# A change to a kernel

A Trainium2 kernel in Tile for eight cores. Each change is traced through the code before it is run; then its result is given, and at the end why.

## The inputs

From the reference program:

~~~python
kernel_name = 'mk_seq_postln_d1_jaxref_r4_d491ce'
~~~

The reference program's inputs, by name, type and shape, before any split over the cores:

~~~text
L0_attn_x: bfloat16 [2, 2048, 256]
L0_attn_Wq_w: bfloat16 [256, 256]
L0_attn_Wq_b: bfloat16 [256]
L0_attn_Wk_w: bfloat16 [256, 256]
L0_attn_Wk_b: bfloat16 [256]
L0_attn_Wv_w: bfloat16 [256, 256]
L0_attn_Wv_b: bfloat16 [256]
L0_attn_convq_w: bfloat16 [256, 256, 3]
L0_attn_convq_b: bfloat16 [256]
L0_attn_convk_w: bfloat16 [256, 256, 3]
L0_attn_convk_b: bfloat16 [256]
L0_attn_qproj_w: bfloat16 [256, 512]
L0_attn_qproj_b: bfloat16 [256]
L0_attn_kproj_w: bfloat16 [256, 512]
L0_attn_kproj_b: bfloat16 [256]
L0_attn_tau1_w: bfloat16 [512, 1, 3]
L0_attn_tau1_b: bfloat16 [512]
L0_attn_tau2_w: bfloat16 [16, 512, 1]
L0_attn_tau2_b: bfloat16 [16]
L0_attn_del1_w: bfloat16 [512, 1, 3]
L0_attn_del1_b: bfloat16 [512]
L0_attn_del2_w: bfloat16 [16, 512, 1]
L0_attn_del2_b: bfloat16 [16]
L0_attn_out_w: bfloat16 [256, 256]
L0_attn_out_b: bfloat16 [256]
L0_ffn_weight: bfloat16 [256, 256]
L0_ffn_bias: bfloat16 [256]
L0_ffn_delta_w: bfloat16 [256, 8]
L0_ffn_delta_act: bfloat16 [1]
~~~

## The kernel

This version passes the check below.

~~~python
from concourse import mybir
import concourse.bass as bass
f32 = mybir.dt.float32
bf16 = mybir.dt.bfloat16
i32 = mybir.dt.int32
ACT = mybir.ActivationFunctionType
ALU = mybir.AluOpType
AX = mybir.AxisListType
L, D = 2048, 256
GROUPS = [list(range(8))]
UQ = 256
NU = 16
def input_shard_spec():
    h = ("core_b", "hbm")
    p = "L0_attn_"
    return {
        p + "x": ("core_a", None, None),
        p + "Wv_w": (h, None),
        p + "qproj_w": (h, None),
        p + "qproj_b": (h,),
        p + "kproj_w": (h, None),
        p + "kproj_b": (h,),
    }
def kernel(tc, ins, outs):
    nc = tc.nc
    I = {k.replace("L0_attn_", "").replace("L0_ffn_", "f_"): v for k, v in ins.items()}
    out = outs[0]
    x = I["x"]
    pid = nc.partition_id()
    a_ = nc.snap(pid // 4)
    g_ = nc.snap(pid % 4)
    dr = nc.dram_tensor("gates", [8, 32, 512], bf16)
    with tc.tile_pool(name="sb", bufs=1) as sb, tc.tile_pool(
        name="wk", bufs=2
    ) as wk, tc.tile_pool(name="ps", bufs=1, space=bass.MemoryType.PSUM) as ps:
        def psA(shape, dt=f32):
            return ps.tile(shape, dt, name="psA", tag="A", bufs=2)
        def psB(shape, dt=f32):
            return ps.tile(shape, dt, name="psB", tag="B", bufs=3)
        def psO(shape, dt=f32):
            return ps.tile(shape, dt, name="psO", tag="O", bufs=1)
        wd = sb.tile([128, 2, 2, 6], bf16, name="wd")
        for k, n in enumerate(("tau1_w", "del1_w")):
            (nc.sync, nc.scalar)[k].dma_start(
                out=wd[:, k], in_=I[n].rearrange("(cc p par) one j -> p cc (par one j)", cc=2, p=128)
            )
        x_sb = sb.tile([128, 16, 256], bf16, name="x_sb")
        for q, e in enumerate((nc.sync, nc.scalar, nc.sync, nc.scalar)):
            e.dma_start(
                out=x_sb[:, 4 * q : 4 * q + 4, :],
                in_=x[0, 512 * q : 512 * q + 512, :].rearrange("(n p) c -> p n c", p=128),
            )
        C_sb, W_sb = {}, {}
        P_sb = sb.tile([128, 512], bf16, name="P_sb")
        for n, e in (("k", nc.sync), ("q", nc.scalar)):
            C_sb[n] = sb.tile([128, 2, 768], bf16, name="C_" + n)
            e.dma_start(
                out=C_sb[n][:], in_=I["conv%s_w" % n].rearrange("(oc p) i j -> p oc (i j)", p=128)
            )
        for n in ("k", "q"):
            W_sb[n] = sb.tile([128, 2, 256], bf16, name="W_" + n)
            nc.sync.dma_start(
                out=W_sb[n][:], in_=I["W%s_w" % n].rearrange("(ic p) c -> p ic c", p=128)
            )
        ident = sb.tile([128, 128], bf16, name="ident")
        zero = sb.tile([128, 512], bf16, name="zero")
        nc.vector.memset(ident[:], 1.0)
        nc.vector.memset(zero[:], 0.0)
        nc.gpsimd.affine_select(
            out=ident[:], in_=ident[:], compare_op=ALU.is_equal, fill=0.0, base=0,
            pattern=[[-1, 128]], channel_multiplier=1,
        )
        nc.gpsimd.dma_start(out=P_sb[64:128, :], in_=I["kproj_w"][:, :])
        nc.gpsimd.dma_start(out=P_sb[0:64, :], in_=I["qproj_w"][:, :])
        b1 = sb.tile([128, 8], bf16, name="b1")
        for k, n in enumerate(("tau1_b", "del1_b")):
            nc.sync.dma_start(
                out=b1[:, 4 * k : 4 * k + 4].rearrange("p (cc par) -> p cc par", cc=2),
                in_=I[n].rearrange("(cc p par) -> p cc par", cc=2, p=128),
            )
        Wt2 = sb.tile([32, 512], bf16, name="Wt2")
        nc.gpsimd.dma_start(out=Wt2[0:16, :], in_=I["tau2_w"].rearrange("h c one -> h (c one)"))
        nc.gpsimd.dma_start(out=Wt2[16:32, :], in_=I["del2_w"].rearrange("h c one -> h (c one)"))
        b2 = sb.tile([32, 1], bf16, name="b2")
        nc.gpsimd.dma_start(out=b2[0:16, :], in_=I["tau2_b"].rearrange("(h one) -> h one", one=1))
        nc.gpsimd.dma_start(out=b2[16:32, :], in_=I["del2_b"].rearrange("(h one) -> h one", one=1))
        bqk = {}
        for n, e in (("k", nc.gpsimd), ("q", nc.sync)):
            t = sb.tile([128, 2, 2], bf16, name="bb_" + n)
            e.dma_start(out=t[:, 0, :], in_=I["W%s_b" % n].rearrange("(ic p) -> p ic", p=128))
            e.dma_start(out=t[:, 1, :], in_=I["conv%s_b" % n].rearrange("(ic p) -> p ic", p=128))
            pb = sb.tile([128, 1], bf16, name="pb_" + n)
            for half in range(2):
                e.dma_start(
                    out=pb[64 * half : 64 * half + 64, :],
                    in_=I["%sproj_b" % n].rearrange("(h one) -> h one", one=1),
                )
            bqk[n] = (t, pb)
        Wv_sb = sb.tile([64, 256], bf16, name="Wv_sb")
        nc.sync.dma_start(out=Wv_sb[:], in_=I["Wv_w"][:, :])
        ow_sb = sb.tile([128, 2, 256], bf16, name="ow_sb")
        fw_sb = sb.tile([128, 2, 256], bf16, name="fw_sb")
        dw_sb = sb.tile([128, 2, 8], bf16, name="dw_sb")
        da_sb = sb.tile([128, 1], bf16, name="da_sb")
        ob_sb = sb.tile([128, 256], bf16, name="ob_sb")
        fb_sb = sb.tile([128, 256], bf16, name="fb_sb")
        bv_sb = sb.tile([128, 2], bf16, name="bv_sb")
        xr = sb.tile([128, 4, 256], bf16, name="xr")
        def late_loads():
            nc.sync.dma_start(out=ow_sb[:], in_=I["out_w"].rearrange("(oc p) c -> p oc c", p=128))
            nc.sync.dma_start(out=fw_sb[:], in_=I["f_weight"].rearrange("(oc p) c -> p oc c", p=128))
            nc.sync.dma_start(out=dw_sb[:], in_=I["f_delta_w"].rearrange("(oc p) c -> p oc c", p=128))
            nc.sync.dma_start(
                out=da_sb[:], in_=I["f_delta_act"].rearrange("(a b) -> a b", a=1).to_broadcast([128, 1])
            )
            nc.sync.dma_start(
                out=ob_sb[:], in_=I["out_b"].rearrange("(a b) -> a b", a=1).to_broadcast([128, 256])
            )
            nc.sync.dma_start(
                out=fb_sb[:], in_=I["f_bias"].rearrange("(a b) -> a b", a=1).to_broadcast([128, 256])
            )
            nc.sync.dma_start(out=bv_sb[:], in_=I["Wv_b"].rearrange("(r p) -> p r", p=128))
            nc.sync.dma_start(
                out=xr[:],
                in_=x.rearrange("one (qb g p) c -> (one g) p qb c", g=4, p=128)[bass.ds(g_, 1)].rearrange(
                    "one p qb c -> (one p) qb c"
                ),
            )
        E = mybir.EngineType
        with tc.manual_schedule(engines={E.PE, E.Activation, E.DVE, E.Pool}):
            warm = psO([128, 512])
            def dummies(n, t, first=True):
                for _ in range(n):
                    nc.tensor.matmul(
                        t[:, 256:512], lhsT=zero[:, 0:128], rhs=zero[:, 0:256],
                        start=first, stop=True, skip_group_check=True,
                    )
            gdum = sb.tile([1, 1], bf16, name="gdum")
            nc.scalar.activation(gdum[:], zero[0:1, 0:1], ACT.Gelu)
            dummies(14, warm)
            xT = sb.tile([128, 2, 2052], bf16, name="xT")
            nc.vector.memset(xT[:, :, 0:2], 0.0)
            nc.vector.memset(xT[:, :, 2050:2052], 0.0)
            QX = sb.tile([128, 2, 2048], bf16, name="QX")
            KX = sb.tile([128, 2, 2048], bf16, name="KX")
            scl = sb.tile([32, 1], f32, name="scl")
            nc.vector.memset(scl[:], 0.5)
            nc.vector.memset(scl[0:16, :], 0.125)
            W2T = sb.tile([128, 8, 128], bf16, name="W2T")
            nc.vector.memset(W2T[:], 0.0)
            cb = {n: sb.tile([128, 1], f32, name="cb_" + n) for n in "qk"}
            for n in "qk":
                nc.vector.memset(cb[n][:], 0.0)
            for b in (32, 96):
                nc.vector.memset(cb["q"][b : b + 16], 1.0)
                nc.vector.memset(cb["q"][b : b + 1], 0.0)
                nc.vector.memset(cb["k"][b : b + 1], 1.0)
            b1f = sb.tile([128, 8], f32, name="b1f")
            nc.gpsimd.tensor_copy(b1f[:], b1[:])
            b2h = sb.tile([32, 1], f32, name="b2h")
            nc.gpsimd.tensor_scalar(b2h[:], b2[:], 0.5, None, op0=ALU.mult)
            sel = sb.tile([128, 4, 2, 2, 128], bf16, name="sel")
            nc.gpsimd.memset(sel[:], 0.0)
            selD = sb.tile([128, 2, 128], bf16, name="selD")
            nc.gpsimd.memset(selD[:], 0.0)
            dl = sb.tile([128, 2, 512], bf16, name="dl")
            nc.gpsimd.memset(dl[:], 0.0)
            mneg = [sb.tile([128, 2, 128], bf16, name="mneg%d" % i) for i in range(2)]
            for t in mneg:
                nc.gpsimd.memset(t[:], 0.0)
            mhalf = sb.tile([128, 1], f32, name="mhalf")
            nc.gpsimd.memset(mhalf[:], -0.5)
            selN = sb.tile([128, 34], bf16, name="selN")
            nc.gpsimd.memset(selN[:], 0.0)
            VX = sb.tile([128, 16, 4, 32], bf16, name="VX")
            nc.gpsimd.memset(VX[:], 1.0)
            for q4 in range(4):
                hh = q4 // 2
                rows = slice(32 * q4, 32 * q4 + 32)
                for c0, w, off in ((16 * hh, 16, 0), (32 + hh, 1, 16)):
                    nc.gpsimd.affine_select(
                        out=selN[rows, c0 : c0 + w], in_=selN[rows, c0 : c0 + w],
                        compare_op=ALU.not_equal, fill=1.0, base=-off,
                        pattern=[[-1, w]], channel_multiplier=1,
                    )
            dg = sb.tile([128, 18, 128], bf16, name="dg")
            wdf = sb.tile([128, 24], f32, name="wdf")
            nc.vector.tensor_copy(wdf[:], wd[:].rearrange("p a b c -> p (a b c)"))
            def diag(i0, i1):
                for i in range(i0, i1):
                    nc.vector.tensor_scalar(dg[:, i, :], ident[:], wdf[:, i : i + 1], None, op0=ALU.mult)
            diag(0, 9)
            for g4 in range(4):
                pt = psB([128, 2, 512], bf16)
                for n in range(4):
                    for cc in range(2):
                        nc.tensor.transpose(
                            pt[:, cc, 128 * n : 128 * n + 128],
                            x_sb[:, 4 * g4 + n, 128 * cc : 128 * cc + 128],
                            ident[:],
                        )
                dst = xT[:, :, 2 + 512 * g4 : 2 + 512 * g4 + 512]
                dummies(2, warm)
                if g4 % 2:
                    nc.scalar.copy(dst, pt[:])
                else:
                    nc.vector.tensor_copy(dst, pt[:])
                    diag(9 if g4 == 0 else 14, 14 if g4 == 0 else 18)
            xo = sb.tile([128, 2, 514], bf16, name="xo")
            nc.vector.tensor_copy(xo[:], xT[:, :, bass.ds(g_ * 512 + 1, 514)])
            gl = sb.tile([128, 8, 512], bf16, name="gl")
            pg = psO([128, 512])
            def conv_pe(i):
                pd = psA([128, 512])
                for j in range(3):
                    nc.tensor.matmul(
                        pd[:], lhsT=dg[:, 3 * i + j, :], rhs=xo[:, (i // 2) % 2, j : j + 512],
                        start=(j == 0), stop=(j == 2),
                    )
                return pd
            def conv_ew(i, e):
                acc = sb.tile([128, 512], f32, name="acc%d" % i)
                cc = (i // 2) % 2
                e.tensor_scalar(acc[:], xo[:, cc, 0:512], wdf[:, 3 * i : 3 * i + 1], None, op0=ALU.mult)
                for j in (1, 2):
                    e.scalar_tensor_tensor(
                        acc[:], xo[:, cc, j : j + 512], wdf[:, 3 * i + j : 3 * i + j + 1], acc[:],
                        op0=ALU.mult, op1=ALU.add,
                    )
                return acc
            def gelu(i, t):
                nc.scalar.activation(gl[:, i, :], t[:], ACT.Gelu, bias=b1f[:, i : i + 1])
            def w2(i, first, last):
                nc.tensor.matmul(pg[:], lhsT=W2T[:, i, :], rhs=gl[:, i, :], start=first, stop=last)
            c6 = conv_ew(6, nc.vector)
            PT = sb.tile([128, 4, 128], bf16, name="PT")
            ptP = psB([128, 4, 128], bf16)
            ptW = psB([128, 4, 32], bf16)
            Bh = sb.tile([128, 2, 2, 3, 64], bf16, name="Bh")
            Bl = sb.tile([128, 2, 2, 3, 64], bf16, name="Bl")
            def foldB(ic):
                pb_ = psB([128, 2, 3, 64])
                for qk, n in enumerate(("q", "k")):
                    hs = slice(64 * qk, 64 * qk + 64)
                    for j in range(3):
                        for oc in range(2):
                            nc.tensor.matmul(
                                pb_[:, qk, j, :],
                                lhsT=C_sb[n][:, oc, ic * 384 + j : ic * 384 + 384 : 3],
                                rhs=PT[:, 2 + oc, hs],
                                start=(oc == 0), stop=(oc == 1 and j != 1),
                            )
                        if j == 1:
                            nc.tensor.matmul(
                                pb_[:, qk, j, :], lhsT=ident[:], rhs=PT[:, ic, hs], start=False, stop=True
                            )
                nc.vector.tensor_copy(Bh[:, ic], pb_[:])
                nc.vector.tensor_tensor(Bl[:, ic], pb_[:], Bh[:, ic], op=ALU.subtract)
            Ah = sb.tile([128, 2, 2, 3, 64], bf16, name="Ah")
            Al = sb.tile([128, 2, 2, 3, 64], bf16, name="Al")
            def foldA(cc):
                pa_ = psB([128, 2, 192])
                for qk, n in enumerate(("q", "k")):
                    k = 0
                    for ic in range(2):
                        for bt in (Bh, Bl):
                            nc.tensor.matmul(
                                pa_[:, qk, :], lhsT=W_sb[n][:, ic, 128 * cc : 128 * cc + 128],
                                rhs=bt[:, ic, qk].rearrange("p j h -> p (j h)"),
                                start=(k == 0), stop=(k == 3),
                            )
                            k += 1
                nc.scalar.copy(Ah[:, cc].rearrange("p a j h -> p a (j h)"), pa_[:])
                nc.vector.tensor_tensor(
                    Al[:, cc].rearrange("p a j h -> p a (j h)"), pa_[:],
                    Ah[:, cc].rearrange("p a j h -> p a (j h)"), op=ALU.subtract,
                )
            gelu(0, conv_pe(0))
            gelu(1, conv_pe(1))
            for k in range(4):
                nc.tensor.transpose(ptP[:, k, :], P_sb[:, 128 * k : 128 * k + 128], ident[:])
            nc.scalar.copy(PT[:], ptP[:])
            gelu(2, conv_pe(2))
            foldB(0)
            c7 = conv_ew(7, nc.vector)
            gelu(3, conv_pe(3))
            for i in range(4):
                cc, par = i // 2, i % 2
                nc.tensor.transpose(
                    ptW[:, i, :], Wt2[:, cc * 256 + par : cc * 256 + 256 : 2], ident[0:32, 0:32]
                )
            nc.scalar.copy(W2T[:, 0:4, 0:16], ptW[:, :, 0:16])
            nc.scalar.copy(W2T[:, 4:8, 16:32], ptW[:, :, 16:32])
            foldB(1)
            gelu(6, c6)
            gelu(4, conv_pe(4))
            gelu(5, conv_pe(5))
            gelu(7, c7)
            for k, i in enumerate((0, 1, 2, 3, 6, 4, 5, 7)):
                w2(i, k == 0, k == 7)
            tg = sb.tile([32, 512], f32, name="tg")
            nc.scalar.activation(tg[:], pg[0:32, :], ACT.Tanh, bias=b2h[:], scale=0.5)
            td = sb.tile([32, 512], bf16, name="td")
            nc.vector.tensor_scalar(td[:], tg[:], scl[:], scl[:], op0=ALU.mult, op1=ALU.add)
            with tc.collective(replica_groups=GROUPS, shared_outs=[dr[:]], sems=1) as cc_:
                (recv,) = cc_.sems
                inc = cc_.remote_dma_broadcast_einops(dr[:], td[:], remote_sem=recv, repeat="R p f -> S R p f")
                cc_.wait_inc(recv, inc, acquire=[dr[:]])
            tb = sb.tile([128, 4, 256], bf16, name="tb")
            def tbload(c, half, e):
                src = dr[bass.ds(a_ * 4 + c, 1), bass.ds(g_ * 4, 4), 256 * half : 256 * half + 256]
                e.dma_start(
                    out=tb[64 * half : 64 * half + 64, c, :],
                    in_=src.rearrange("one h t -> (one h) t").unsqueeze(1).to_broadcast([4, 16, 256]),
                )
            for half, e in ((0, nc.sync), (1, nc.gpsimd)):
                tbload(0, half, e)
                src = dr.rearrange("(a pr hf) h t -> a hf pr h t", a=2, hf=2)[
                    bass.ds(a_, 1), half, :, bass.ds(g_ * 4 + 16, 4), :
                ]
                e.dma_start(
                    out=dl[64 * half : 64 * half + 4], in_=src.rearrange("one pr h t -> (one h) pr t")
                )
            for c in range(1, 4):
                for half in range(2):
                    tbload(c, half, nc.sync)
            foldA(0)
            foldA(1)
            for s, r0 in ((2, 0), (2, 16), (3, 48), (0, 0), (0, 48), (1, 16)):
                nc.vector.tensor_copy(
                    sel[:, s].rearrange("q a p (hh r) -> q (a p) hh r", hh=2)[:, :, :, r0 : r0 + 16],
                    ident[:].rearrange("q (ap hh d) -> q ap hh d", hh=2, d=16),
                )
            nc.vector.tensor_tensor(
                selD[:].rearrange("q p (hh r) -> q (p hh) r", hh=2)[:, :, 33], ident[:, 0:4], ident[:, 64:68],
                op=ALU.add,
            )
            btot, bed = {}, {}
            nbed = sb.tile([128, 1], f32, name="nbed")
            def biases(n):
                qk = "qk".index(n)
                bt_, pbias = bqk[n]
                pbz = psB([128, 4])
                for j in range(3):
                    k = 0
                    for ic in range(2):
                        for bt in (Bh, Bl):
                            for half in range(2):
                                nc.tensor.matmul(
                                    pbz[64 * half : 64 * half + 64, j : j + 1], lhsT=bt[:, ic, qk, j, :],
                                    rhs=bt_[:, 0, ic : ic + 1], start=(k == 0), stop=(k == 3),
                                )
                            k += 1
                for oc in range(2):
                    for half in range(2):
                        nc.tensor.matmul(
                            pbz[64 * half : 64 * half + 64, 3:4], lhsT=PT[:, 2 + oc, 64 * qk : 64 * qk + 64],
                            rhs=bt_[:, 1, oc : oc + 1], start=(oc == 0), stop=(oc == 1),
                        )
                bc = sb.tile([128, 5], f32, name="bc_" + n)
                nc.vector.tensor_copy(bc[:, 0:4], pbz[:])
                nc.vector.tensor_copy(bc[:, 4:5], pbias[:])
                tot = sb.tile([128, 1], f32, name="btot_" + n)
                nc.vector.tensor_reduce(tot[:], bc[:], axis=AX.X, op=ALU.add)
                btot[n], bed[n] = tot, bc
                if n == "k":
                    nc.gpsimd.tensor_scalar(nbed[:], bc[:, 2:3], -1.0, None, op0=ALU.mult)
            hi = {"k": sb.tile([128, 2, 512], bf16, name="hi_k"), "q": sb.tile([128, 4, 256], bf16, name="hi_q")}
            lo = {"k": sb.tile([128, 2, 512], bf16, name="lo_k"), "q": sb.tile([128, 4, 256], bf16, name="lo_q")}
            qp = sb.tile([128, 4, 256], f32, name="qp")
            qf = sb.tile([128, 4, 256], f32, name="qf")
            def project(n, c, pool):
                qk = "qk".index(n)
                w = 512 if n == "k" else 256
                pp = pool([128, w])
                k = 0
                for cc in range(2):
                    for at in (Ah, Al):
                        for j in range(3):
                            for half in range(2):
                                t0 = 2 * w * c + w * half + j + 1
                                nc.tensor.matmul(
                                    pp[64 * half : 64 * half + 64, :], lhsT=at[:, cc, qk, j, :],
                                    rhs=xT[:, cc, t0 : t0 + w], start=(k == 0), stop=(k == 11),
                                )
                            k += 1
                        yield pp
                if c == 0:
                    nc.vector.tensor_tensor(pp[0:64, 0:1], pp[0:64, 0:1], bed[n][0:64, 0:1], op=ALU.subtract)
                elif n == "k":
                    nc.scalar.activation(
                        pp[64:128, w - 1 : w], pp[64:128, w - 1 : w], ACT.Identity, bias=nbed[64:128, :]
                    )
                elif c == 3:
                    nc.vector.tensor_tensor(
                        pp[64:128, w - 1 : w], pp[64:128, w - 1 : w], bed[n][64:128, 2:3], op=ALU.subtract
                    )
                if n == "k":
                    nc.scalar.activation(hi["k"][:, c], pp[:], ACT.Identity, bias=btot["k"][:])
                    yield pp
                    nc.vector.scalar_tensor_tensor(
                        lo["k"][:, c], pp[:], btot["k"][:], hi["k"][:, c], op0=ALU.add, op1=ALU.subtract
                    )
                else:
                    nc.scalar.activation(qp[:, c], pp[:], ACT.Identity, bias=btot["q"][:])
            def krep(pair, p, half_ev, halves=(0, 1)):
                pk = {half: psB([128, 512]) for half in halves}
                for m, (w, t) in enumerate(((sel[:, 2, :, p, :], hi["k"]), (None, dl), (sel[:, 3, :, p, :], lo["k"]))):
                    for half in halves:
                        hb = slice(64 * half, 64 * half + 64)
                        nc.tensor.matmul(
                            pk[half][:],
                            lhsT=selD[hb, p, :] if w is None else w[hb, half, :], rhs=t[hb, pair],
                            start=(m == 0), stop=(m == 2),
                        )
                for half in halves:
                    dst = KX[:, p, 1024 * pair + 512 * half : 1024 * pair + 512 * half + 512]
                    src = pk[half][:]
                    if half == half_ev:
                        nc.vector.tensor_scalar(dst, src, cb["k"][:], None, op0=ALU.add)
                    else:
                        nc.scalar.activation(dst, src, ACT.Identity, bias=cb["k"][:])
            def qsplit(c, e, src=None):
                e.tensor_tensor(qf[:, c], qp[:, c], tb[:, c], op=ALU.mult)
                (nc.scalar.copy if e is nc.vector else e.tensor_copy)(hi["q"][:, c], qf[:, c])
                e.tensor_tensor(lo["q"][:, c], qf[:, c], hi["q"][:, c], op=ALU.subtract)
            def qrep(c, ps_=(0, 1)):
                for p in ps_:
                    pq = psB([128, 2, 256])
                    for half in range(2):
                        for m, t in enumerate((hi, lo)):
                            nc.tensor.matmul(
                                pq[:, half], lhsT=sel[:, m, half, p, :], rhs=t["q"][:, c],
                                start=(m == 0), stop=(m == 1),
                            )
                    nc.scalar.activation(
                        QX[:, p, 512 * c : 512 * c + 512].rearrange("q (a b) -> q a b", a=2), pq[:],
                        ACT.Identity, bias=cb["q"][:],
                    )
            def drain(g):
                for _ in g:
                    pass
            biases("k")
            biases("q")
            drain(project("q", 0, psA))
            k0 = project("k", 0, psA)
            for _ in range(4):
                next(k0)
            qsplit(0, nc.vector)
            next(k0)
            drain(k0)
            k1 = project("k", 1, psO)
            next(k1)
            qrep(0, (0,))
            krep(0, 0, 1)
            nc.scalar.activation(gdum[:], zero[0:1, 0:1], ACT.Exp)
            next(k1)
            late_loads()
            WvT = sb.tile([128, 2, 64], bf16, name="WvT")
            def wvt():
                pt = psB([128, 2, 64], bf16)
                for cc in range(2):
                    nc.tensor.transpose(pt[:, cc, :], Wv_sb[:, 128 * cc : 128 * cc + 128], ident[0:64, 0:64])
                nc.scalar.copy(WvT[:], pt[:])
            def vproj(hf):
                pv = psB([128, 8, 64])
                for n in range(8):
                    for cc in range(2):
                        t0 = 2 + 128 * (8 * hf + n)
                        nc.tensor.matmul(
                            pv[:, n, :], lhsT=xT[:, cc, t0 : t0 + 128], rhs=WvT[:, cc, :],
                            start=(cc == 0), stop=(cc == 1),
                        )
                nc.scalar.copy(
                    VX[:, 8 * hf : 8 * hf + 8, :, 0:16], pv[:].rearrange("p n (h d) -> p n h d", h=4)
                )
            owT = sb.tile([128, 2, 256], bf16, name="owT")
            def owt(ch):
                pt = psB([128, 2, 128], bf16)
                for oc in range(2):
                    nc.tensor.transpose(pt[:, oc, :], ow_sb[:, oc, 128 * ch : 128 * ch + 128], ident[:])
                nc.scalar.copy(owT[:, ch, :].rearrange("p (a b) -> p a b", a=2), pt[:])
            obf = sb.tile([128, 256], f32, name="obf")
            xres = sb.tile([128, 4, 256], f32, name="xres")
            def resid():
                pob = psB([128, 256])
                for r in range(2):
                    nc.tensor.matmul(
                        pob[:], lhsT=bv_sb[:, r : r + 1].to_broadcast([128, 128]), rhs=owT[:, r, :],
                        start=(r == 0), stop=(r == 1),
                    )
                nc.scalar.copy(obf[:], pob[:])
                nc.gpsimd.tensor_tensor(obf[:], obf[:], ob_sb[:], op=ALU.add)
                for qb in range(4):
                    nc.gpsimd.tensor_tensor(xres[:, qb], xr[:, qb], obf[:], op=ALU.add)
            sca = sb.tile([128, 17], f32, name="sca")
            scb = sb.tile([128, 17], f32, name="scb")
            rscb = sb.tile([128, 17], f32, name="rscb")
            wmul = sb.tile([128, 16], f32, name="wmul")
            fwf = sb.tile([128, 512], f32, name="fwf")
            def scales():
                nc.scalar.activation(sca[:, 0:16].rearrange("p (a b) -> p a b", a=2), dw_sb[:], ACT.Tanh, scale=4.0)
                nc.scalar.activation(sca[:, 16:17], da_sb[:], ACT.Tanh, scale=4.0)
                nc.scalar.activation(scb[:], sca[:], ACT.Exp, scale=0.34657359027997264)
                nc.scalar.activation(rscb[:], sca[:], ACT.Exp, scale=-0.34657359027997264)
                nc.gpsimd.tensor_scalar(wmul[:], scb[:, 0:16], scb[:, 16:17], None, op0=ALU.mult)
                nc.gpsimd.tensor_scalar(rsc4[:], rscb[:, 16:17], 4.0, None, op0=ALU.mult)
                nc.gpsimd.tensor_copy(fwf[:], fw_sb[:].rearrange("p a b -> p (a b)"))
            rsc4 = sb.tile([128, 1], f32, name="rsc4")
            def quantise(dst, src, nb, inv_extra, mul_extra, e, sfx, pre=None, e2=None):
                am = wk.tile([128, nb], f32, name="am" + sfx)
                s3 = src.rearrange("p (b k) -> p b k", k=32)
                nc.vector.tensor_reduce(am[:], s3, axis=AX.X, op=ALU.max, apply_absolute_value=True)
                if pre is None:
                    e.tensor_scalar(am[:], am[:], 1e-30, None, op0=ALU.max)
                else:
                    e.tensor_scalar(am[:], am[:], pre, 1e-30, op0=ALU.mult, op1=ALU.max)
                yield 2
                pw = wk.tile([128, nb], f32, name="pw" + sfx)
                nc.vector.tensor_scalar(
                    pw[:].bitcast(i32), am[:].bitcast(i32), 0x7F800000, None, op0=ALU.bitwise_and
                )
                yield 1
                iv = wk.tile([128, nb], f32, name="iv" + sfx)
                nc.vector.reciprocal(iv[:], pw[:])
                if pre is not None:
                    e.tensor_scalar(iv[:], iv[:], pre, inv_extra, op0=ALU.mult, op1=ALU.mult)
                else:
                    e.tensor_tensor(iv[:], iv[:], inv_extra, op=ALU.mult)
                    e.tensor_scalar(iv[:], iv[:], 4.0, None, op0=ALU.mult)
                xs = wk.tile([128, nb * 32], f32, name="xs" + sfx)
                mg = wk.tile([128, nb * 32], f32, name="mg" + sfx)
                nh = 2 if e is nc.vector else 1
                parts = [(slice(k * nb // nh, (k + 1) * nb // nh), slice(32 * nb * k // nh, 32 * nb * (k + 1) // nh)) for k in range(nh)]
                wide = lambda t, b: t[:, b].unsqueeze(2).to_broadcast([128, nb // nh, 32])
                v3 = lambda t: t.rearrange("p (b k) -> p b k", k=32)
                for b, f in parts:
                    e.tensor_tensor(v3(xs[:, f]), v3(src[:, f]), wide(iv, b), op=ALU.mult)
                for b, f in parts:
                    e.tensor_scalar(xs[:, f], xs[:, f], 6.0, -6.0, op0=ALU.min, op1=ALU.max)
                if mul_extra is not None:
                    e.tensor_tensor(pw[:], pw[:], mul_extra, op=ALU.mult)
                e.tensor_scalar(pw[:], pw[:], 0.25, None, op0=ALU.mult)
                yield 4
                e = e2 or e
                for b, f in parts:
                    nc.vector.tensor_scalar(
                        mg[:, f].bitcast(i32), xs[:, f].bitcast(i32), 0x7F800000, None, op0=ALU.bitwise_and
                    )
                for b, f in parts:
                    e.tensor_scalar(mg[:, f], mg[:, f], 1.0, 6291456.0, op0=ALU.max, op1=ALU.mult)
                for b, f in parts:
                    e.tensor_tensor(xs[:, f], xs[:, f], mg[:, f], op=ALU.add)
                for b, f in parts:
                    e.tensor_tensor(xs[:, f], xs[:, f], mg[:, f], op=ALU.subtract)
                for b, f in parts:
                    e.tensor_tensor(v3(dst[:, f]), v3(xs[:, f]), wide(pw, b), op=ALU.mult)
            fwq = sb.tile([128, 2, 256], bf16, name="fwq")
            fwT = sb.tile([128, 2, 256], bf16, name="fwT")
            wq = quantise(
                fwq[:].rearrange("p a b -> p (a b)"), fwf[:], 16, rscb[:, 0:16], wmul[:], nc.gpsimd, "w"
            )
            def fwt(dc):
                pt = psB([128, 2, 128], bf16)
                for oc in range(2):
                    nc.tensor.transpose(pt[:, oc, :], fwq[:, oc, 128 * dc : 128 * dc + 128], ident[:])
                nc.scalar.copy(fwT[:, dc, :].rearrange("p (a b) -> p a b", a=2), pt[:])
            Osb = {}
            def SA(i, hh):
                u, qt, kh = order[i]
                qs, p = divmod(u, 2)
                if ("mx", u) not in Osb:
                    Osb["mx", u] = wk.tile([128, 2, 2, 2], f32, name="mx", bufs=3)
                mx = Osb["mx", u]
                q0 = UQ * qs + 128 * qt
                b = 64 * hh
                tl = psA([128, 1024])
                for c in range(2):
                    k0 = 1024 * kh + 512 * c
                    nc.tensor.matmul(
                        tl[:, 512 * c : 512 * c + 512], lhsT=QX[b : b + 64, p, q0 : q0 + 128],
                        rhs=KX[b : b + 64, p, k0 : k0 + 512], start=True, stop=True,
                    )
                    yield
                nc.vector.tensor_reduce(mx[:, qt, hh, kh : kh + 1], tl[:], axis=AX.X, op=ALU.max)
                if i == final[u] and hh == 1:
                    nc.vector.tensor_reduce(
                        mneg[u % 2][:, :, 32:128:64], mx[:], axis=AX.X, op=ALU.max, negate=True
                    )
            def mpath(u):
                qs, p = divmod(u, 2)
                q0 = UQ * qs
                mn = mneg[u % 2]
                pm = psB([128, 256])
                for qt in range(2):
                    nc.tensor.matmul(
                        pm[:, 128 * qt : 128 * qt + 128], lhsT=mn[:, qt, :], rhs=ident[:], start=True, stop=True
                    )
                for hh in range(2):
                    r = 64 * hh + 32
                    (nc.scalar.copy if u < NU - 1 else nc.vector.tensor_copy)(
                        QX[r : r + 1, p, q0 : q0 + UQ], pm[r : r + 1, :]
                    )
            Pt = {}
            def SB(j, hhs):
                u, s = divmod(j, 4)
                qs, p = divmod(u, 2)
                q0 = UQ * qs
                for c in range(2):
                    tl = {hh: psB([128, 2, UQ]) for hh in hhs}
                    for kk in range(2):
                        kt = 4 * s + 2 * c + kk
                        for hh in hhs:
                            b = 64 * hh
                            nc.tensor.matmul(
                                tl[hh][:, kk, :], lhsT=KX[b : b + 64, p, 128 * kt : 128 * kt + 128],
                                rhs=QX[b : b + 64, p, q0 : q0 + UQ], start=True, stop=True,
                            )
                    for hh in hhs:
                        pt_ = wk.tile([128, 2, UQ], bf16, name="Pt", bufs=16)
                        nc.scalar.activation(pt_[:], tl[hh][:], ACT.Exp)
                        Pt[j, c, hh] = pt_
                    yield
            def SBt(j):
                u, s = divmod(j, 4)
                qs, p = divmod(u, 2)
                q0 = UQ * qs
                for c in range(2):
                    tl = psA([128, 2, 2, UQ])
                    for kk in range(2):
                        kt = 4 * s + 2 * c + kk
                        for hh in range(2):
                            b = 64 * hh
                            nc.tensor.matmul(
                                tl[:, hh, kk, :], lhsT=KX[b : b + 64, p, 128 * kt : 128 * kt + 128],
                                rhs=QX[b : b + 64, p, q0 : q0 + UQ], start=True, stop=True,
                            )
                    pt_ = wk.tile([128, 2, 2, UQ], bf16, name="Pt2", bufs=4)
                    nc.scalar.activation(pt_[:], tl[:], ACT.Exp)
                    for hh in range(2):
                        Pt[j, c, hh] = pt_[:, hh]
                    yield
            def PV(j):
                u, s = divmod(j, 4)
                qs, p = divmod(u, 2)
                if s == 0:
                    Osb["ps", u] = psO([128, UQ])
                po = Osb["ps", u][:]
                for c in range(2):
                    for kk in range(2):
                        for hh in range(2):
                            kt = 4 * s + 2 * c + kk
                            q4 = 2 * hh + kk
                            nc.tensor.matmul(
                                po[32 * q4 : 32 * q4 + 32, :], lhsT=VX[:, kt, 2 * p + hh, :],
                                rhs=Pt[j, c, hh][:, kk, :], start=(kt < 2), stop=(kt >= 14),
                                skip_group_check=True,
                            )
                if s == 3:
                    ob = wk.tile([128, UQ], bf16, name="Osb", bufs=3)
                    (nc.scalar.copy if u != NU - 2 else nc.vector.tensor_copy)(ob[:], po)
                    Osb["sb", u] = ob
            snd = {}
            def norm(u):
                qs, p = divmod(u, 2)
                qb, h = divmod(qs, 2)
                if p == 0 and h == 0:
                    snd[qb] = wk.tile([128, 8, 64], bf16, name="snd")
                pn = psB([128, 2, 34])
                for t in range(2):
                    nc.tensor.matmul(
                        pn[:, t, :], lhsT=Osb["sb", u][:, 128 * t : 128 * t + 128], rhs=selN[:],
                        start=True, stop=True,
                    )
                rl = wk.tile([128, 2, 2], f32, name="rl")
                nc.vector.reciprocal(rl[:], pn[:, :, 32:34])
                nc.vector.tensor_tensor(
                    snd[qb][:, 2 * h : 2 * h + 2, 32 * p : 32 * p + 32].rearrange("q t (h d) -> q t h d", h=2),
                    pn[:, :, 0:32].rearrange("q t (h d) -> q t h d", h=2),
                    rl[:].unsqueeze(3).to_broadcast([128, 2, 2, 16]), op=ALU.mult,
                )
                if p == 1:
                    (nc.vector if u == 15 else nc.gpsimd).tensor_copy(
                        snd[qb][:, 4 + 2 * h : 4 + 2 * h + 2, :], snd[qb][:, 2 * h : 2 * h + 2, :]
                    )
            def ln_stats(y, sfx):
                st = wk.tile([128, 6], f32, name="st" + sfx)
                nc.vector.bn_stats(st[:], y)
                yield 1
                ag = wk.tile([128, 2], f32, name="ag" + sfx)
                nc.vector.bn_aggr(ag[:], st[:])
                rs = wk.tile([128, 1], f32, name="rs" + sfx)
                nc.gpsimd.tensor_scalar(rs[:], ag[:, 1:2], 1e-5, None, op0=ALU.add)
                nc.gpsimd.tensor_tensor(rs[:], rs[:], mhalf[:], op=ALU.pow)
                return ag, rs
            def post(qb):
                e = nc.vector if qb == 3 else nc.gpsimd
                rc = wk.tile([128, 8, 64], bf16, name="rc")
                with tc.collective(replica_groups=GROUPS, shared_outs=[rc[:]], sems=1) as c_:
                    (rv,) = c_.sems
                    inc = c_.remote_dma_broadcast_einops(
                        rc[:], snd[qb][:], remote_sem=rv, rearrange="R p S t -> S p R t"
                    )
                    c_.wait_inc(rv, inc, acquire=[rc[:]])
                own = wk.tile([128, 256], bf16, name="own")
                e.tensor_copy(
                    own[:].rearrange("p (r c) -> p r c", r=4), rc[:, bass.ds(a_ * 4, 4), :]
                )
                yield 5 if qb == 2 else 6
                pt_ = psB([128, 2, 128], bf16)
                for ch in range(2):
                    nc.tensor.transpose(pt_[:, ch, :], own[:, 128 * ch : 128 * ch + 128], ident[:])
                oT = wk.tile([128, 2, 128], bf16, name="oT")
                nc.scalar.copy(oT[:], pt_[:])
                if qb == 3:
                    held[0]((nc.scalar, nc.scalar))
                yield 2
                ph = psB([128, 256])
                for ch in range(2):
                    nc.tensor.matmul(ph[:], lhsT=oT[:, ch, :], rhs=owT[:, ch, :], start=(ch == 0), stop=(ch == 1))
                y = wk.tile([128, 256], f32, name="y")
                nc.vector.tensor_tensor(y[:], ph[:], xres[:, qb], op=ALU.add)
                yield 1
                ag, rs = yield from ln_stats(y[:], "a")
                y1 = wk.tile([128, 256], f32, name="y1")
                e.tensor_scalar(y1[:], y[:], ag[:, 0:1], None, op0=ALU.subtract)
                yield 4
                xq = wk.tile([128, 256], bf16, name="xq")
                yield from quantise(xq[:], y1[:], 8, rsc4[:], None, e, "a", rs[:], nc.vector if qb > 1 else e)
                yb = wk.tile([128, 256], f32, name="yb")
                nc.gpsimd.tensor_scalar(yb[:], y1[:], rs[:], None, op0=ALU.mult)
                nc.gpsimd.tensor_tensor(yb[:], yb[:], fb_sb[:], op=ALU.add)
                yield 1 if qb == 2 else 6
                pt_ = psB([128, 2, 128], bf16)
                for dc in range(2):
                    nc.tensor.transpose(pt_[:, dc, :], xq[:, 128 * dc : 128 * dc + 128], ident[:])
                xqT = wk.tile([128, 2, 128], bf16, name="xqT")
                nc.scalar.copy(xqT[:], pt_[:])
                yield 1 if qb == 2 else 2
                pz = psB([128, 256])
                for dc in range(2):
                    nc.tensor.matmul(pz[:], lhsT=xqT[:, dc, :], rhs=fwT[:, dc, :], start=(dc == 0), stop=(dc == 1))
                z = wk.tile([128, 256], f32, name="z")
                nc.vector.tensor_tensor(z[:], pz[:], yb[:], op=ALU.add)
                yield 1
                ag, rs = yield from ln_stats(z[:], "b")
                zo = wk.tile([128, 256], bf16, name="zo")
                (nc.vector if qb > 1 else e).tensor_scalar(zo[:], z[:], ag[:, 0:1], rs[:], op0=ALU.subtract, op1=ALU.mult)
                ev = wk.tile([128, 8, 256], bf16, name="ev")
                with tc.collective(replica_groups=GROUPS, shared_outs=[ev[:]], sems=1) as c_:
                    (rv,) = c_.sems
                    inc = c_.remote_dma_broadcast_einops(ev[:], zo[:], remote_sem=rv, repeat="R p f -> S p R f")
                    c_.wait_inc(rv, inc, acquire=[ev[:]])
                def store(engs):
                    for b in range(2):
                        engs[b].dma_start(
                            out=out[b, 512 * qb : 512 * qb + 512, :].rearrange("(g p) c -> p g c", p=128),
                            in_=ev[:, 4 * b : 4 * b + 4, :],
                        )
                if qb == 2:
                    held.append(store)
                else:
                    store((nc.sync, nc.scalar if qb == 3 else nc.sync))
            held = []
            todo = {}
            def at(step, f, *args):
                todo.setdefault(step, []).append((f, args))
            def chain(step, gen):
                n = next(gen, None)
                if n is not None:
                    at(step + n, chain, step + n, gen)
            order = [(0, qt, kh) for kh in range(2) for qt in range(2)]
            order += [(u, qt, kh) for u in range(1, NU) for qt in range(2) for kh in range(2)]
            final = {u: max(i for i, o in enumerate(order) if o[0] == u) for u in range(NU)}
            q1 = project("q", 1, psO)
            q2 = project("q", 2, psB)
            q3 = project("q", 3, psB)
            def qproj(h0, g, c):
                for k in range(5):
                    at(h0 + k, next, g, None)
                at(h0 + 5, qsplit, c, nc.gpsimd)
            for _ in range(4):
                at(1, next, k1, None)
            at(2, krep, 1, 0, -1)
            at(3, qrep, 0, (1,))
            for h_, pair, half in ((4, 0, 1), (5, 0, 0), (6, 1, 1), (7, 1, 0)):
                at(h_, krep, pair, 1, -1, (half,))
            at(6, wvt)
            at(8, vproj, 0)
            at(9, vproj, 1)
            qproj(8, q1, 1)
            at(15, qrep, 1, (0,))
            at(17, qrep, 1, (1,))
            qproj(18, q2, 2)
            at(36, qrep, 2)
            qproj(30, q3, 3)
            at(44, qrep, 3)
            at(25, owt, 0)
            at(26, owt, 1)
            at(28, resid)
            at(17, scales)
            at(20, chain, 20, wq)
            at(39, fwt, 0)
            at(40, fwt, 1)
            nb = 0
            pv = 0
            h = 0
            extra = set()
            rest = 0
            issued = {}
            while pv < 64 or any(k >= h for k in todo):
                i, hh = divmod(h, 2)
                work = [SA(i, hh)] if i < 64 else []
                if h >= 2 * 64 and nb < 128:
                    if nb % 2:
                        work.append(SB(nb // 2, (rest,)))
                        issued[nb] = h
                        nb += 1
                    else:
                        work.append(SBt(nb // 2))
                        issued[nb] = issued[nb + 1] = h
                        nb += 2
                else:
                    for _ in range(2 if h in extra else 1):
                        if nb < 128 and h >= 2 * final[nb // 8] + 4:
                            head = rest if nb % 2 else 1 - hh
                            rest = 1 - head
                            work.append(SB(nb // 2, (head,)))
                            issued[nb] = h
                            nb += 1
                for _ in range(3):
                    for w in work:
                        next(w, None)
                for u in range(NU):
                    if h == 2 * final[u] + 2:
                        mpath(u)
                if pv < 64 and 2 * pv + 1 < nb and issued[2 * pv + 1] + (1 if i < 64 else 0) < h:
                    PV(pv)
                    if pv % 4 == 3:
                        at(h + 1, norm, pv // 4)
                    if pv % 16 == 15:
                        at(h + 1, lambda s, q: chain(s, post(q)), h + 1, pv // 16)
                    pv += 1
                for f, args in todo.pop(h, []):
                    f(*args)
                h += 1
~~~

## The check

Each version is built for the chip and then run in the instruction-level simulator with its race detector on. The run must end, and the outputs must be finite and agree with the reference within bounds. A version can fail by a data race, a semaphore race, a deadlock, NaN or inf, wrong values, a read of memory that it has not written, or a refusal by the build. The simulator fills memory that was never written with NaN and refuses most reads of bytes that still belong to an earlier tile. Tile gives a tile its slot at its first write; tiles of one tag take their slots in the order in which the code first writes them, while other ready work may be reordered; a deadlock over slots is found when the kernel is built. The race detector takes semaphore waits and drains, with what follows from them, as order. Queue order serves between TensorE's matmuls and transposes, except in the row-tile case below; on another engine it does not order a compute instruction's write after an earlier compute instruction's read, whatever the distance. It also counts as data races, when nothing orders them, two engines on one PSUM bank and 32-partition quadrant, reads included; two matmuls from different row tiles of one tiling mode into one bank and quadrant; and two Pool instructions in which different Q7 cores both read or both write the same 16 partitions, the cores being counted from each operand's start partition. A wait on an engine's compute instruction covers its earlier compute instructions. Most reads of SBUF or PSUM bytes last written under another tensor's name are refused, padding included.

## Change 1, to the kernel above

~~~diff
--- before.py
+++ after.py
@@ -462,17 +462,17 @@
                 for cc in range(2):
                     nc.tensor.transpose(pt[:, cc, :], Wv_sb[:, 128 * cc : 128 * cc + 128], ident[0:64, 0:64])
                 nc.scalar.copy(WvT[:], pt[:])
-            def vproj(hf):
-                pv = psB([128, 8, 64])
-                for n in range(8):
+            def vproj(g):
+                pv = psB([128, 4, 64])
+                for n in range(4):
                     for cc in range(2):
-                        t0 = 2 + 128 * (8 * hf + n)
+                        t0 = 2 + 128 * (4 * g + n)
                         nc.tensor.matmul(
                             pv[:, n, :], lhsT=xT[:, cc, t0 : t0 + 128], rhs=WvT[:, cc, :],
                             start=(cc == 0), stop=(cc == 1),
                         )
                 nc.scalar.copy(
-                    VX[:, 8 * hf : 8 * hf + 8, :, 0:16], pv[:].rearrange("p n (h d) -> p n h d", h=4)
+                    VX[:, 4 * g : 4 * g + 4, :, 0:16], pv[:].rearrange("p n (h d) -> p n h d", h=4)
                 )
             owT = sb.tile([128, 2, 256], bf16, name="owT")
             def owt(ch):
@@ -773,28 +773,48 @@
             order += [(u, qt, kh) for u in range(1, NU) for qt in range(2) for kh in range(2)]
             final = {u: max(i for i, o in enumerate(order) if o[0] == u) for u in range(NU)}
             q1 = project("q", 1, psO)
-            q2 = project("q", 2, psB)
-            q3 = project("q", 3, psB)
-            def qproj(h0, g, c):
-                for k in range(5):
-                    at(h0 + k, next, g, None)
-                at(h0 + 5, qsplit, c, nc.gpsimd)
-            for _ in range(4):
-                at(1, next, k1, None)
+            def qproj(hs, g, c):
+                for h_ in hs:
+                    at(h_, next, g, None)
+                at(hs[-1] + 1, qsplit, c, nc.gpsimd)
+            def qpart(c, s):
+                pp = psB([128, 64])
+                k = 0
+                for cc in range(2):
+                    for aw in (Ah, Al):
+                        for j in range(3):
+                            for half in range(2):
+                                t0 = 512 * c + 256 * half + 64 * s + j + 1
+                                nc.tensor.matmul(
+                                    pp[64 * half : 64 * half + 64, :], lhsT=aw[:, cc, 0, j, :],
+                                    rhs=xT[:, cc, t0 : t0 + 64], start=(k == 0), stop=(k == 11),
+                                )
+                            k += 1
+                nc.scalar.activation(qp[:, c, 64 * s : 64 * s + 64], pp[:], ACT.Identity, bias=btot["q"][:])
+                if c == 3 and s == 3:
+                    nc.gpsimd.tensor_tensor(
+                        qp[64:128, 3, 255:256], qp[64:128, 3, 255:256], bed["q"][64:128, 2:3], op=ALU.subtract
+                    )
+            def qparts(hs, c):
+                for s, h_ in enumerate(hs):
+                    at(h_, qpart, c, s)
+                at(hs[-1], qsplit, c, nc.gpsimd)
             at(2, krep, 1, 0, -1)
             at(3, qrep, 0, (1,))
             for h_, pair, half in ((4, 0, 1), (5, 0, 0), (6, 1, 1), (7, 1, 0)):
                 at(h_, krep, pair, 1, -1, (half,))
-            at(6, wvt)
-            at(8, vproj, 0)
-            at(9, vproj, 1)
-            qproj(8, q1, 1)
+            at(4, wvt)
+            for g, h_ in enumerate((5, 6, 7, 10)):
+                at(h_, vproj, g)
+            qproj((9, 10, 11, 12, 12), q1, 1)
             at(15, qrep, 1, (0,))
-            at(17, qrep, 1, (1,))
-            qproj(18, q2, 2)
-            at(36, qrep, 2)
-            qproj(30, q3, 3)
-            at(44, qrep, 3)
+            at(19, qrep, 1, (1,))
+            qparts((22, 26, 30, 34), 2)
+            at(38, qrep, 2, (0,))
+            at(42, qrep, 2, (1,))
+            qparts((46, 50, 54, 58), 3)
+            at(62, qrep, 3, (0,))
+            at(66, qrep, 3, (1,))
             at(25, owt, 0)
             at(26, owt, 1)
             at(28, resid)
~~~

### Trace

1. The diff in order.
 - `vproj`: argument `hf` becomes `g`, the psB tile shrinks from [128, 8, 64] to [128, 4, 64], and VX is written four key tiles at a time.
 - `q2`, `q3`: the two psB generators are dropped; `q1` stays on psO.
 - `qproj`: it now takes a list of steps.
 - The lines `for _ in range(4):` / `at(1, next, k1, None)` are deleted.
 - `qpart`/`qparts`: new; psB tile [128, 64], writes `qp[:, c, 64*s:64*s+64]`, and a Pool subtract on `qp[64:128, 3, 255:256]`.
 - Steps: wvt 4, vproj 5, 6, 7, 10, q1 at 9..12, qrep 1 at 15 and 19, qparts at 22..34 and 46..58, qrep 2 at 38 and 42, qrep 3 at 62 and 66.

2. `vproj`. For g = 0, t0 = 2 + 128n with n = 0..3; for g = 3, key tiles 12..15, t0 up to 2 + 1920 = 1922, end 2050 of 2052. The psB tile takes 4·64·4 = 1024 bytes, inside one bank. Together the four calls write VX tiles 0..15, columns 0:16, as before. `wvt` at step 4 writes WvT before vproj at step 5. The evacuation `nc.scalar.copy` reads PSUM and writes bf16 SBUF, which ScalarE may do.

3. Is VX ready for the first PV? `final[0]` is 3, so SB units start at h = 10; nb becomes 1 at 10 and 2 at 11, giving `issued[1]` = 11. The test `issued[1] + 1 < h` makes PV(0) run at h = 13. vproj's last call is at h = 10. All of VX is traced before that.

4. `q1` on psO. project("q") yields four times, after each (cc, at) pair, and a fifth `next` runs the activation into `qp[:, 1]` and ends. The steps (9, 10, 11, 12, 12) make five. PV(0) takes psO at h = 13, after q1's last accessor was traced at 12, so the one O buffer passes on in code order. qsplit 1 lands at 13 and qrep 1 at 15.

5. `qpart` arithmetic. The old origin was 2·256·c + 256·half + j + 1; the new one is `512 * c + 256 * half + 64 * s + j + 1`. For c = 3, half = 1, s = 3, j = 2: 1536 + 256 + 192 + 3 = 1987, end 2051, within 2052. k runs 0..11, so start and stop fall on the right matmuls. The halves go to partitions 0:64 and 64:128, different quadrants, so one `start` does not clear the other's bits: the Trainium skill's page on PSUM gives the zero region as the bank times the quadrants written.

6. `qpart` edge and legality. The old correction for c = 3 subtracted `bed[n][64:128, 2:3]` at column 255 in PSUM; the new one subtracts it afterwards in SBUF fp32, on Pool. Both operands are SBUF, partitions 64:128, so GpSimd stays out of PSUM. Subtracting after the bias gives the same sum up to fp32 rounding. At step 58 `qpart(3, 3)` is queued in `todo` before `qsplit(3)`, so the reader is traced after the writer.

7. Readers of QX. Chunk 2 is first used by u = 8, i = 32, h = 64; qrep 2 is at 38 and 42. Chunk 3 is first used by u = 12, i = 48, h = 96; qrep 3 is at 62 and 66. Chunk 1 with p = 1 is u = 5, h = 40, against qrep at 19. mpath writes rows 32 and 96 at 2·final + 2, after these. The moved steps hold.

8. The deleted `k1` calls. Was something else left to finish k1? `k1 = project("k", 1, psO)` is followed by `next(k1)`, then `qrep(0, (0,))`, `krep(0, 0, 1)`, and a second `next(k1)`. The generator yields four times in its matmul loops, a fifth time after the `hi["k"]` activation, and a sixth resume writes `lo["k"]`. Two calls were made outside the loop; the four at step 1 supplied resumes three to six: the matmuls of cc = 1, then hi, then lo.

9. Search of the remaining text for k1: neither hunk adds a `next(k1)` or `drain(k1)`, and the new `qproj` and `qparts` do not advance k1. So k1 stops after the matmuls of cc = 0 (k = 0..5 of 12). `hi["k"][:, 1]` and `lo["k"][:, 1]` have no writer: k0 writes only index c = 0, and no memset covers hi_k or lo_k.

10. Who reads them? At step 2 `at(2, krep, 1, 0, -1)` runs krep with pair = 1, p = 0. Its matmuls take `rhs=t[hb, pair]` with t = hi["k"], then dl, then lo["k"]. The first reads `hi["k"][0:64, 1]`, 512 bf16 columns never written. The tile itself has a slot, since index 0 was written, and its pool has bufs=1 with a name of its own, so no printed line writes those bytes. The simulator holds NaN there.

11. Consequence. The product puts NaN in pk, the ScalarE evacuation carries it to `KX[:, 0, 1024:2048]`, and SA at i = 2 (h = 4) multiplies by it. The krep calls at steps 6 and 7 for p = 1 repeat the read. No later write repairs it.

12. Does k1's open group on psO add an earlier fault? Its accumulation has no stop, and q1's tile takes the bank at step 9 with `start=True`. That is after step 2, and k1's PSUM tile has only TensorE accessors, so its release waits on nothing missing. No slot cycle follows from it.

13. Weighing. The vproj, qpart and moved schedule lines close. The unfinished k1 is certain on every schedule: krep at step 2 reads half of hi_k and lo_k which nobody writes. The NaN that follows is the same fault seen later; the read of unwritten memory comes first. The forecast is a failure by a read of memory never written.

Verdict before the run: it reads memory that it has not written, or goes out of bounds (chance of passing: 2 in 100).

### Result

The version read memory that it had not written, or went out of bounds.

~~~text
concourse.bass_interp.WorkerFailure: Worker process crashed during simulation: 1 (exit code 1), 2 (exit code 1), 3 (exit code 1), 4 (exit code 1), 5 (exit code 1), 6 (exit code 1), 7 (exit code 1), 8 (exit code 1)
Worker 1 raised RuntimeError: Attempt to read data for sbuf tensor hi_k_503 (id: 64) accessed memory that's uninitialized
(The other workers' errors are in this exception's `raised`, and on stderr.)
~~~

## Trying a fix

Step 9 already finds this fault, and step 10 names its reader. The message's `hi_k_503` is the tile `hi_k`, read by `krep` with `pair` 1. Restoring the four deleted `next(k1)` calls at step 1 finishes both `hi["k"][:, 1]` and `lo["k"][:, 1]`.

~~~diff
--- before.py
+++ after.py
@@ -778,4 +778,6 @@
                     at(h_, next, g, None)
                 at(hs[-1] + 1, qsplit, c, nc.gpsimd)
+            for _ in range(4):
+                at(1, next, k1, None)
             def qpart(c, s):
                 pp = psB([128, 64])
~~~

Two earlier resumes plus four make six: the last matmuls, then hi, then lo, all before `krep` at step 2. The psO tile is evacuated long before q1 takes it at step 9. What remains is a second fault behind the first, chiefly the Pool subtract in `qpart`, which starts at partition 64 and so uses other Q7 cores than the full-width Pool work around it. The passing kernel's `affine_select` calls at offset partitions make that less likely. Chance of passing: 84 in 100.

The patched version passed the check.

The run confirms that the two restored lines cure the fault and that no second fault stops this check; the patched version was not run on a chip. It also clears the risk named in the forecast, the Pool subtract from partition 64, for this check alone. Nothing of the change is given up but the deletion of those lines: the new `vproj`, `qpart` and steps stay, though no run tested them singly. The code shows no other unfinished generator.

## Why change 1 failed

The rule is the check's own: most reads of memory that was not written are refused, here the read of `hi_k` by `krep`'s matmul. Before the change, the four resumes queued for step 1 put both writers ahead of the first `krep` with pair 1.

A chip would be harmed too (not run): by the code, the matmuls would take whatever bytes lie in SBUF, and `KX` columns 1024 to 2047 would be wrong for both p.

The trace in hindsight. The forecast was right, by the real cause. Step 8 decided it by counting resumes; steps 9 and 10 found no other writer and named the reader. Steps 3, 5 and 7 hold when recounted.

The NaN path of step 11 was not run, since the read was refused first. The patched version keeps the new `vproj`, `qpart` and step numbers and passes, which settles those for this check. No second fault was found; the trace did not weigh the Q7 cores of the new Pool subtract, a risk that the forecast of the try raised and the run did not bear out.

To carry over. When a change reschedules generators that are advanced by scattered `next` calls, count the resumes left for each one against its yields, including generators the new code no longer mentions, and check that the writes after its last yields are still reached before their readers.
